# A change to a kernel

A Trainium2 kernel in Tile. Each change is traced through the code before it is run; then its result is given, and at the end why.

## The inputs

The reference program's inputs, by name, type and shape:

~~~text
x: float32 [4096, 512]
adj: int32 [4096, 4096]
L0_gnn_W: float32 [8, 512, 64]
L0_gnn_a: float32 [8, 128, 1]
L1_gnn_W1: float32 [8, 512, 64]
L1_gnn_a1: float32 [8, 128]
L1_gnn_Wo: float32 [512, 512]
L1_gnn_ao: float32 [1024]
L1_gnn_lin1_w: float32 [512, 1024]
L1_gnn_lin1_b: float32 [1024]
L1_gnn_lin2_w: float32 [1024, 512]
L1_gnn_lin2_b: float32 [512]
~~~

## The kernel

This version passes the check below. Parts that the changes do not touch are left out, as marked.

~~~python
# ... lines 1 to 3 stand in the diff
import concourse.tile as tile
from concourse import mybir
from concourse.bass import ts
from concourse.masks import make_identity
from concourse._compat import with_exitstack
F32 = mybir.dt.float32
BF16 = mybir.dt.bfloat16
I32 = mybir.dt.int32
U8 = mybir.dt.uint8
I8 = mybir.dt.int8
AF = mybir.ActivationFunctionType
OP = mybir.AluOpType
AX = mybir.AxisListType
PSUM = bass.MemoryType.PSUM
DRAM = bass.MemoryType.DRAM
P = 128
N = 4096
F = 512
NT = N // P
NB = 512
NBLK = N // NB
NJ = NB // P
FC = F // P
G = 2
MG = 8
HID = 1024
HC = HID // P
HF = F // 2
# ... lines 32 to 34 left out
HS = 8
DM = 64
HN = P // 2
GC = 6
GB = 7
KW = 512
FAR = -1e30
WIDE = 21
# ... lines 43 to 55 left out
class Part:
    def __init__(self, t, lo, hi, last):
        self.t, self.lo, self.hi, self.last = t, lo, hi, last
        top = t * P
        r = 3 if t == 0 else 1
        self.segs = []
        j = lo
        while j < hi:
            lim = min(hi, (j // 1024 + 1) * 1024)
# ... lines 65 to 83 left out
        room = lambda lam: math.ceil((lam + 4.2 * math.sqrt(lam)) / P)
        self.n = room(sum(lams))
        self.chunks = [min(room(lam), self.n) for lam in lams]
        self.blocks = max(self.chunks)
# ... lines 88 to 91 left out
        steps = math.ceil(self.n / GC)
        size = min(max(1, round(self.n / steps / 2)), GC // 2)
        for _ in range(steps - 1):
# ... lines 95 to 105 left out
    cuts = [0, 256, 1024, 2304, N]
# ... lines 107 to 109 left out
    def __init__(self, name, heads, dim, dest_first):
        self.name, self.heads, self.dim, self.dest_first = name, heads, dim, dest_first
        self.aug = heads > 1
        self.width = dim + 1 if self.aug else dim
# ... lines 114 to 131 left out
):
    nc = tc.nc
    st0 = Stage("l0", 8, 64, dest_first=False)
    st1 = Stage("l1", 8, 64, dest_first=True)
    st2 = Stage("l2", 1, 512, dest_first=True)
    const = ctx.enter_context(tc.tile_pool(name="const", bufs=1))
    dram = ctx.enter_context(tc.tile_pool(name="dram", bufs=1, space=DRAM))
# ... lines 139 to 147 left out
    for st in (st0, st1, st2):
        hs = st.heads
        st.h_d = dram.tile([N, hs * st.width], F32, name=f"h_{st.name}")
        st.d_row = dram.tile([hs * NT, P], F32, name=f"drow_{st.name}")
        st.u_row = dram.tile([hs * NT, P], F32, name=f"urow_{st.name}")
        st.v_row = dram.tile([hs * NT, P], F32, name=f"vrow_{st.name}")
        st.s = const.tile([P, hs, NT], F32, name=f"s_{st.name}")
        st.d = const.tile([P, hs, NT], F32, name=f"d_{st.name}")
        st.d2 = const.tile([P, hs, NT], F32, name=f"d2_{st.name}")
# ... lines 157 to 159 left out
    def load_projection(pool, st, w, a):
        hs, dm = st.heads, st.dim
        w_sb = pool.tile([P, FC, hs, dm], F32, name=f"w_{st.name}")
        for c in range(FC):
            nc.sync.dma_start(w_sb[:, c], w[:, ts(c, P), :].rearrange("k f o -> f k o"))
        wa = pool.tile([P, FC, 2, hs], F32, name=f"wa_{st.name}")
        with tc.tile_pool(name=f"wload_{st.name}", bufs=2) as wp:
            for side in range(2):
                ab = wp.tile([P, hs, dm], F32, name="ab")
                nc.sync.dma_start(ab, a[:, ts(side, dm)].partition_broadcast(P))
                at = side if st.dest_first else 1 - side
                for c in range(FC):
                    prod = wp.tile([P, hs, dm], F32, name="prod")
                    nc.vector.tensor_mul(prod, w_sb[:, c], ab)
                    nc.vector.tensor_reduce(wa[:, c, at, :], prod, AX.X, OP.add)
        return w_sb, wa
    def project(sb, ps, st, proj, src, t):
        w_sb, wa = proj
        hs, dm = st.heads, st.dim
        xt = sb.tile([P, FC, P], F32, name="xt")
        pt = ps.tile([P, FC, P], F32, name="pt")
# ... lines 181 to 183 left out
        ph = ps.tile([P, hs, dm], F32, name="ph")
# ... lines 185 to 199 left out
        for lo in range(0, total, P):
# ... lines 201 to 206 left out
    def row_shifts(st, first):
        hs = st.heads
        with tc.tile_pool(name=f"mx_{st.name}", bufs=1) as big, tc.tile_pool(
            name=f"mx2_{st.name}", bufs=2
        ) as sb, tc.tile_pool(name=f"mxp_{st.name}", bufs=2, space=PSUM) as ps:
# ... lines 212 to 226 left out
                    raw = sb.tile([P, N], I32, name="raw")
# ... lines 228 to 261 left out
        cs = pool.tile([P, w], F32, name="cs")
        step = w if w <= 512 else w // 2
        for lo in range(0, w, step):
# ... lines 265 to 272 left out
        tiles = []
# ... lines 274 to 331 left out
        hs, dm, w = st.heads, st.dim, st.width
# ... lines 333 to 381 left out
            xr = sb.tile([P, F], F32, name="xr")
            nc.sync.dma_start(xr, x[ts(b * NJ + j, P), :])
            nc.gpsimd.tensor_add(o[:, j, :], o[:, j, :], xr)
        tiles = [o[:, j, :] for j in range(NJ)]
# ... lines 386 to 391 left out
    with tc.tile_pool(name="pre1", bufs=1) as big, tc.tile_pool(name="pre", bufs=3) as sb, \
            tc.tile_pool(name="prep", bufs=2, space=PSUM) as ps:
        proj = load_projection(big, st0, w0, a0)
        for t in range(NT):
            xr = sb.tile([P, F], F32, name="xr")
            nc.sync.dma_start(xr, x[ts(t, P), :])
            project(sb, ps, st0, proj, xr, t)
    row_shifts(st0, first=True)
    heads_attention(st0, True, st1, (w1, a1), finish0)
    row_shifts(st1, first=False)
    heads_attention(st1, False, st2, (wo, ao), finish1)
    st = st2
    row_shifts(st, first=False)
    with tc.tile_pool(name="big_l2", bufs=1) as big, tc.tile_pool(name="sb_l2", bufs=2) as sb, \
            tc.tile_pool(name="wk_l2", bufs=2) as wk, \
            tc.tile_pool(name="acc_l2", bufs=1, space=PSUM) as pacc, \
            tc.tile_pool(name="ps_l2", bufs=1, space=PSUM) as ps:
# ... lines 409 to 428 left out
        cs = big.tile([P, FC], F32, name="cs")
        nc.vector.tensor_copy(cs, pcs)
        for b in range(NBLK):
# ... lines 432 to 471 left out
                xr = sb.tile([P, F], F32, name="xr")
# ... lines 473 to 480 left out
            tiles = [y[:, j, :] for j in range(NJ)]
# ... lines 482 to 502 left out
):
    nc = tc.nc
    pts = parts()
    for n, p in enumerate(pts):
        p.first = sum(q.n for q in pts[:n])
        p.at = sum(q.blocks for q in pts[:n])
    total = sum(p.n for p in pts)
    blocks_ = sum(p.blocks for p in pts)
    most = max(p.blocks for p in pts)
    longest = max(p.n for p in pts)
    kmax = max(p.k for p in pts)
    widest = max(sum(p.n for p in pts if p.t == t) for t in range(NT))
    const = ctx.enter_context(tc.tile_pool(name="sconst", bufs=1))
    dram = ctx.enter_context(tc.tile_pool(name="sdram", bufs=1, space=DRAM))
# ... lines 517 to 519 left out
    ident_b = const.tile([P, P], BF16, name="s_identb")
# ... lines 521 to 524 left out
    nc.gpsimd.memset(share, 1.0 / N)
    eps = const.tile([P, 1], F32, name="s_eps")
    nc.gpsimd.memset(eps, EPS)
    iota_n = const.tile([P, P], F32, name="iota_n")
    nc.gpsimd.iota(iota_n, [[1, P]], base=0, channel_multiplier=0, allow_small_or_imprecise_dtypes=True)
    half = const.tile([P, 2], F32, name="half")
    nc.gpsimd.memset(half, 0.0)
    for h in range(2):
        nc.gpsimd.memset(half[h * HN : (h + 1) * HN, h : h + 1], 0.5)
    idx = const.tile([P, total], I32, name="idx")
    nl = const.tile([P, total], F32, name="nl")
    hole = const.tile([P, total, 3], BF16, name="hole")
    nc.gpsimd.memset(hole, 0.0)
    s1 = const.tile([P, blocks_ * P], BF16, name="s1")
    class Stage2:
        def __init__(self, name, heads, dim, dest_first):
            self.name, self.heads, self.dim, self.dest_first = name, heads, dim, dest_first
            self.row = F + heads if heads > 1 else F + 2
            self.part = HF + heads // 2
            self.wide = HF + heads
            self.table = dram.tile([N + 1, self.row], F32, name=f"table_{name}")
            self.s = const.tile([P, NT, heads], F32, name=f"ss_{name}")
            self.s3 = const.tile([P, NT, 2, 3, heads], BF16, name=f"s3_{name}")
            self.xparts = const.tile([P, FC, NT], F32, name=f"xparts_{name}")
    st0 = Stage2("t0", 8, 64, dest_first=False)
# ... lines 550 to 556 stand in the diff
            for j in range(2):
                mine = st.w[:, c, j, :HF]
                if hs > 1:
                    nc.sync.dma_start(
                        mine.rearrange("p (k o) -> p k o", o=dm),
                        w[ts(j, hs // 2), ts(c, P), :].rearrange("k f o -> f k o"),
# ... lines 563 to 586 stand in the diff
            nc.tensor.transpose(pt[:, c, :], src[:, ts(c, P)], ident)
        xt = sb.tile([P, FC, P], F32, name="xt")
        for c in range(FC):
            nc.scalar.activation(
# ... lines 591 to 604 stand in the diff
        if hs == 1:
            nc.scalar.copy(hrow[:, 0:1], ones[:n])
        for j, ph in enumerate(halves):
            part = HF + hs // 2 if hs > 1 else HF + j
            at = j * st.part if hs > 1 else 1 + j * HF
            nc.scalar.copy(hrow[:, at : at + part], ph[:n, :part])
        nc.sync.dma_start(st.table[t * P : t * P + n, :], hrow)
        st.hrow = hrow
        if t < NT:
            for j, ph in enumerate(halves):
                m = hs // 2 if hs > 1 else 1 - j
                if m:
                    nc.scalar.copy(st.s[:, t, j * m : (j + 1) * m], ph[:, st.wide - m :])
    def split_s(sb, st, lo, n):
        shape = [P, n, 2, st.heads]
        s2 = sb.tile([P, 8, 2, HS], F32, name="s2")[:, :n, :, : st.heads]
        nc.vector.tensor_tensor(
            s2,
            st.s[:, lo : lo + n, None, :].to_broadcast(shape),
            half[:, None, :, None].to_broadcast(shape),
            op=OP.mult,
        )
        part = st.s3[:, lo : lo + n]
        nc.vector.tensor_copy(part[:, :, :, 0, :], s2)
        nc.vector.tensor_sub(s2, s2, part[:, :, :, 0, :])
        nc.vector.tensor_copy(part[:, :, :, 1, :], s2)
        nc.vector.tensor_sub(part[:, :, :, 2, :], s2, part[:, :, :, 1, :])
    def project_mean(sb, ps, st):
        mean = sb.tile([P, FC], F32, name="mean")
        nc.vector.tensor_reduce(mean, st.xparts, AX.X, OP.add)
        nc.vector.tensor_scalar_mul(mean, mean, 1.0 / N)
        project_out(sb, st, project_in(ps, st, lambda c: mean[:, c : c + 1], 1), NT, 1)
    def mean_of_all_but(pool, ps, st, t):
        rest = pool.tile([P, 2, FC], F32, name="rest_mean")
        for i, (lo, hi) in enumerate(((0, t), (t + 1, NT))):
# ... lines 640 to 645 left out
        halves = project_in(ps, st, lambda c: rest[:, 0, c : c + 1], 1)
# ... lines 647 to 649 left out
        for j, ph in enumerate(halves):
            part = HF + st.heads // 2 if st.heads > 1 else HF + j
# ... lines 652 to 655 left out
        lo = 0 if st.heads > 1 else 1
        mid = st.row // 2
        for a, b in ((lo, mid), (mid, st.row)):
            pm = ps.tile([P, st.wide], F32, name="ph")
# ... lines 660 to 662 left out
    def edge_constants(big):
        frac = big.tile([P, KW], BF16, name="frac")
# ... lines 665 to 668 left out
        places = big.tile([P, N // KW, P], BF16, name="places")
# ... lines 670 to 674 left out
        iota_e = big.tile([P, most * P], F32, name="iota_e")
        nc.gpsimd.iota(iota_e, [[1, most * P]], base=0, channel_multiplier=0, allow_small_or_imprecise_dtypes=True)
        iota_k = big.tile([P, longest, kmax], F32, name="iota_k")
        nc.gpsimd.iota(iota_k, [[-P, longest], [1, kmax]], base=0, channel_multiplier=0, allow_small_or_imprecise_dtypes=True)
        row1 = big.tile([P, 2], F32, name="row1")
        nc.gpsimd.iota(row1, [[0, 2]], base=1, channel_multiplier=1, allow_small_or_imprecise_dtypes=True)
# ... lines 681 to 684 left out
        own_b = big.tile([P, kmax + 2], BF16, name="own_b")
        nc.gpsimd.memset(own_b, 0.0)
        nc.gpsimd.tensor_copy(own_b[:, kmax:], own)
        before = big.tile([P, P], F32, name="before")
        nc.gpsimd.memset(before, 1.0)
        nc.gpsimd.affine_select(
            before, before, pattern=[[1, P]], compare_op=OP.is_gt, fill=0.0, base=0, channel_multiplier=-1
        )
        nc.gpsimd.memset(before[:HN, HN:], 0.0)
        after = big.tile([P, P], F32, name="after")
        nc.gpsimd.memset(after, -1.0)
        nc.gpsimd.affine_select(
            after, after, pattern=[[-1, P]], compare_op=OP.is_ge, fill=0.0, base=0, channel_multiplier=1
        )
        nc.gpsimd.tensor_copy(before[HN:, HN:], after[HN:, HN:])
        values = []
        for i, value in enumerate((-8192.0, 2.0**-14 - 1.0)):
            tile_ = big.tile([P, 1], F32, name=f"value{i}")
            nc.gpsimd.memset(tile_, value)
            values.append(tile_)
        def by_parts(name, of, rows=slice(0, P), rest=None):
            out_ = big.tile([P, len(pts)], F32, name=name)
            if rest is not None:
                nc.gpsimd.memset(out_, rest)
            v = 0
            while v < len(pts):
                e = v
                while e < len(pts) and of(pts[e]) == of(pts[v]):
                    e += 1
                nc.gpsimd.memset(out_[rows, v:e], float(of(pts[v])))
                v = e
            return out_
# ... lines 717 to 734 stand in the diff
        counts = big.tile([P, nv], F32, name="counts")
# ... lines 736 to 782 stand in the diff
            nc.scalar.activation(signs, lst, AF.Sign, bias=under, accum_out=balance)
            deg = degs[:, v : v + 1]
            nc.gpsimd.tensor_scalar(deg, balance, 0.5, k / 2, op0=OP.mult, op1=OP.add)
            sum_ = deg
            if p.lo > 0:
                nc.gpsimd.tensor_add(degsum, degsum, deg)
                sum_ = degsum
            elif not p.last:
                nc.gpsimd.tensor_copy(degsum, deg)
# ... lines 792 to 879 stand in the diff
        nc.vector.tensor_scalar(worst[:, 0:1], worst[:, 0:1], 1.0, None, op0=OP.is_ge)
# ... lines 881 to 888 stand in the diff
        nc.tensor.matmul(pf[:1], worst[:, 0:1], ones, start=True, stop=True)
        nc.vector.tensor_copy(flag, pf[:1])
    def blocks_in(p, lo, m):
        out = []
        for i in range(p.blocks):
            mine = [(g, c - lo) for g, c in enumerate((i, p.off + i)) if i < p.chunks[g] and lo <= c < lo + m]
            if len(mine) == 2:
                out.append((i, slice(0, 2), slice(mine[0][1], mine[1][1] + 1, p.off)))
            elif mine:
                g, c = mine[0]
                out.append((i, slice(g, g + 1), slice(c, c + 1)))
        return out
    class Unit:
        def __init__(self, t, runs, slots):
            self.t, self.runs, self.slots = t, runs, slots
            self.chunks = [c for first, n in runs for c in range(first, first + n)]
            self.n = len(self.chunks)
            self.first = self.last = False
        def cut(self, m):
            (first, n), = self.runs
            one = Unit(self.t, [(first, m)], [[k for k in slots if k < m] for slots in self.slots])
            two = Unit(self.t, [(first + m, n - m)], [[k - m for k in slots if k >= m] for slots in self.slots])
            one.first, two.last = self.first, self.last
            return [one, two]
        def pick(self, a, base=0):
            at = 0
            for first, n in self.runs:
                yield slice(at, at + n), a[:, first - base : first - base + n]
                at += n
# ... lines 918 to 930 left out
    class Attention:
        def __init__(self, st, gp, wk, pacc, ps):
            self.st, self.gp, self.wk, self.pacc, self.ps = st, gp, wk, pacc, ps
            self.s, self.ls, self.acc, self.den, self.seen = {}, {}, {}, {}, {}
# ... lines 935 to 945 left out
        def spread(self, t):
            st, hs = self.st, self.st.heads
            base, n = parts_of(t)[0].first, sum(p.n for p in parts_of(t))
            wide = n > WIDE
            for name, of in (("s", self.s), ("ls", self.ls)):
                of[t] = self.wk.tile(
# ... lines 952 to 1002 left out
                u.wp = self.ps.tile([P, GC, hs], F32, name="wp")
# ... lines 1004 to 1086 left out
        nc.scalar.activation(ex, o, AF.Relu, scale=-1.0)
        nc.scalar.activation(ex, ex, AF.Exp, scale=-1.0)
# ... lines 1089 to 1097 left out
        nc.scalar.activation(r, lg, AF.Exp, scale=-0.5)
# ... lines 1099 to 1104 left out
    def heads_layer(gp, wk, sb, pp, st, nxt, fetch, finish, clear):
        many = [t for i in range(8) for t in (1 + i, NT // 2 - 1 - i)][: NT // 2 - 1]
# ... lines 1107 to 1110 left out
        with tc.tile_pool(name=f"ha_{st.name}", bufs=2, space=PSUM, reuse_waits="tile") as pacc, \
                tc.tile_pool(name=f"hp_{st.name}", bufs=1, space=PSUM, reuse_waits="tile") as one, \
                tc.tile_pool(name=f"hq_{st.name}", bufs=2, space=PSUM, reuse_waits="tile") as ps, \
# ... lines 1114 to 1130 left out
            def norm(t, o, rest):
                rest()
                xt = turn_in(pp, ps, nxt, o, t)
# ... lines 1134 to 1150 left out
            ways, out_ = [], set()
            for i, u in enumerate(units):
                pos = order.index(u.t)
                spread = None
                if u.first and pos + 2 < NT:
# ... lines 1156 to 1158 left out
                if i + 1 < len(units):
                    at.weights(units[i + 1])
                if i == len(units) - 3:
                    mrow = mean_of_all_but(pp, ps, nxt, u.t)
                at.add(u)
                if i + GB < len(units):
                    at.gather(units[i + GB])
                run(split)
                run(rows)
                run(norm)
                if u.first and pos > 0:
                    ways.append((divide, order[pos - 1]))
                    run(divide)
                if spread:
                    spread()
            ways.append((divide, order[-1]))
            while ways:
                for of in (project, rows, split, norm, divide):
                    run(of)
                    if of is rows and len(out_) == NT:
                        finish_mean(ps, nxt, mrow)
    layers = ctx.enter_context(ExitStack())
    late = layers.enter_context(tc.tile_pool(name="late", bufs=1, side="right"))
# ... lines 1182 to 1208 stand in the diff
    pp = layers.enter_context(tc.tile_pool(name="lp", bufs=2, side="right", reuse_waits="tile"))
    more = layers.enter_context(tc.tile_pool(name="lg", bufs=GB - GT, side="right", reuse_waits="tile"))
    turns = [0]
    def gp():
        turns[0] += 1
        return (keep if (turns[0] - 1) % GB < GT else more).tile([P, GC, F + HS], F32, name="g")
    def fetch0(t):
        xr = sb.tile([P, F], F32, name="xr", bufs=3)
        nc.sync.dma_start(xr, x[ts(t, P), :])
        return xr
    def finish0(o, t, xr):
        nc.vector.tensor_add(o, o, xr)
        norm = layernorm(sb, o)
        def rest():
            norm()
            nc.sync.dma_start(x1_d[ts(t, P), :], o)
        return rest
    heads_layer(gp, wk, sb, pp, st0, st1, fetch0, finish0, True)
    heads_layer(gp, wk, sb, pp, st1, st2, lambda t: None, lambda o, t, _: elu(sb, o), False)
    layers.close()
    with tc.tile_pool(name="tb", bufs=1, side="right", reuse_waits="tile") as big, \
            tc.tile_pool(name="ta", bufs=2, space=PSUM, reuse_waits="tile") as pacc, \
            tc.tile_pool(name="tp", bufs=1, space=PSUM, reuse_waits="tile") as ps, tc.manual_schedule():
        few = NT - 12
        blocks = [[NT - 1, NT - 2], [NT - 3 - i for i in range(NJ)]]
        blocks += [[1 + b, few // 2 - b, few // 2 + 1 + b, few - b] for b in range(few // NJ)]
# ... lines 1235 to 1240 left out
        at = Attention(st2, lambda: keep.tile([P, GC, F + HS], F32, name="g"), wk, pacc, ps)
# ... lines 1242 to 1256 left out
        def turn(t, o):
# ... lines 1258 to 1263 left out
            pt = ps.tile([P, FC, P], F32, name="pt")
# ... lines 1265 to 1267 left out
            if j == nb - 1:
                per = HC // nb
# ... lines 1270 to 1291 left out
            xr = sb.tile([P, F], F32, name="xr", bufs=3)
# ... lines 1293 to 1309 left out
        for last, block in zip(blocks, blocks[1:]):
            chunks = sum(u.n for u in units if u.t in block)
            pace.update((t, 2 * len(last) / chunks) for t in block)
        due, folded = 0.0, None
        for i, u in enumerate(units):
            if i == 2:
                pb = ps.tile([P, HC], F32, name="pt")
# ... lines 1317 to 1359 left out
    full = nc.values_load(flag[0:1, 0:1], min_val=0, max_val=P, skip_runtime_bounds_check_because="a sum of 128 zeros and ones")
    with tc.If(full > 0):
        dense_path(tc, x, adj, adj_t, *rest)
def kernel(**inputs):
# ... lines 1364 to 1383 left out
    arrays, args = {}, []
    for name, a in host.items():
        a = np.ascontiguousarray(a)
        arrays[f"in_{name}_dram"] = a
        args.append(
            nc.dram_tensor(f"in_{name}_dram", a.shape, mybir.dt.from_np(a.dtype), kind="ExternalInput").ap()
# ... lines 1390 to 1395 left out
~~~

## The check

Each version is built for the chip and then run in the instruction-level simulator with its race detector on. The run must end, and the outputs must be finite and agree with the reference within bounds. A version can fail by a data race, a semaphore race, a deadlock, NaN or inf, wrong values, a read of memory that it has not written, or a refusal by the build. The simulator fills memory that was never written with NaN and refuses most reads of bytes that still belong to an earlier tile. Tile gives a tile its slot at its first write; tiles of one tag take their slots in the order in which the code first writes them, while other ready work may be reordered; a deadlock over slots is found when the kernel is built.

## Change 1, to the kernel above

~~~diff
--- before.py
+++ after.py
@@ -1,3 +1,5 @@
+import heapq
+import itertools
 import math
 from contextlib import ExitStack
 import concourse.bass as bass
@@ -550,7 +552,7 @@
     st1 = Stage2("t1", 8, 64, dest_first=True)
     st2 = Stage2("t2", 1, 512, dest_first=True)
     x1_d = dram.tile([N, F], F32, name="sx1_d")
-    def load_projection(pool, st, w, a):
+    def load_projection(pool, sb, st, w, a):
         hs, dm = st.heads, st.dim
         st.w = pool.tile([P, FC, 2, st.wide], F32, name=f"sw_{st.name}")
         for c in range(FC):
@@ -563,24 +565,27 @@
                     )
                 else:
                     nc.sync.dma_start(mine, w[0, ts(c, P), ts(j, HF)])
-        with tc.tile_pool(name=f"swload_{st.name}", bufs=2) as wp:
-            for side in range(2):
-                ab = wp.tile([P, hs, dm], F32, name="sab")
-                nc.sync.dma_start(ab, a[:, ts(side, dm)].partition_broadcast(P))
-                d = (side == 1) == st.dest_first
-                for c in range(FC):
-                    prod = wp.tile([P, 2, HF], F32, name="sprod")
-                    nc.gpsimd.tensor_mul(
-                        prod, st.w[:, c, :, :HF], ab.rearrange("p h d -> p (h d)").rearrange("p (j f) -> p j f", j=2)
-                    )
-                    if hs > 1:
-                        at = HF if d else HF + hs // 2
-                        nc.vector.tensor_reduce(
-                            st.w[:, c, :, at : at + hs // 2],
-                            prod.rearrange("p j (h d) -> p j h d", d=dm), AX.X, OP.add,
-                        )
-                    else:
-                        nc.vector.tensor_reduce(st.w[:, c, int(d), HF:], prod, AX.XY, OP.add)
+        def products(side, c, ab):
+            prod = sb.tile([P, 2, HF], F32, name="sprod")
+            nc.gpsimd.tensor_mul(
+                prod, st.w[:, c, :, :HF], ab.rearrange("p h d -> p (h d)").rearrange("p (j f) -> p j f", j=2)
+            )
+            return lambda: sums(side, c, prod)
+        def sums(side, c, prod):
+            d = (side == 1) == st.dest_first
+            if hs > 1:
+                at = HF if d else HF + hs // 2
+                nc.vector.tensor_reduce(
+                    st.w[:, c, :, at : at + hs // 2],
+                    prod.rearrange("p j (h d) -> p j h d", d=dm), AX.X, OP.add,
+                )
+            else:
+                nc.vector.tensor_reduce(st.w[:, c, int(d), HF:], prod, AX.XY, OP.add)
+        for side in range(2):
+            ab = sb.tile([P, 8 * 64], F32, name="sab", bufs=1).rearrange("p (h d) -> p h d", d=dm)
+            nc.sync.dma_start(ab, a[:, ts(side, dm)].partition_broadcast(P))
+            for c in range(FC):
+                yield lambda: products(side, c, ab)
     def turn_in(sb, ps, st, src, t):
         pt = ps.tile([P, FC, P], F32, name="pt", tag="ph")
         for c in range(FC):
@@ -591,14 +596,22 @@
                 xt[:, c, :], pt[:, c, :], AF.Copy, accum_out=st.xparts[:, c, t : t + 1]
             )
         return xt
+    def project_half(ps, st, columns, j, n=P):
+        ph = ps.tile([P, st.wide], F32, name="ph")
+        for c in range(FC):
+            nc.tensor.matmul(ph[:n], columns(c), st.w[:, c, j], start=(c == 0), stop=(c == FC - 1))
+        return ph
     def project_in(ps, st, columns, n=P):
-        halves = []
-        for j in range(2):
-            ph = ps.tile([P, st.wide], F32, name="ph")
-            for c in range(FC):
-                nc.tensor.matmul(ph[:n], columns(c), st.w[:, c, j], start=(c == 0), stop=(c == FC - 1))
-            halves.append(ph)
-        return halves
+        return [project_half(ps, st, columns, j, n) for j in range(2)]
+    def part_out(st, hrow, ph, j, t, n=P):
+        hs = st.heads
+        part = HF + hs // 2 if hs > 1 else HF + j
+        at = j * st.part if hs > 1 else 1 + j * HF
+        nc.scalar.copy(hrow[:n, at : at + part], ph[:n, :part])
+        if t < NT:
+            m = hs // 2 if hs > 1 else 1 - j
+            if m:
+                nc.scalar.copy(st.s[:, t, j * m : (j + 1) * m], ph[:, st.wide - m :])
     def project_out(sb, st, halves, t, n=P):
         hs = st.heads
         hrow = sb.tile([P, F + HS], F32, name="hrow")[:n, : st.row]
@@ -717,18 +730,42 @@
         others = slice(HN, P)
         mids = by_parts("mids", lambda p: 0.5 - p.chunks[1] * P, others, 0.5)
         ends_at = by_parts("ends_at", lambda p: -p.n * P, others, 0.0)
-        return frac, places, iota_e, iota_k, row1, own_b, before, values, mids, ends_at, by_parts
-    def signs_of(sb, t, pieces=1):
-        raw = sb.tile([P, N], I32, name="raw", bufs=2)
-        sg = sb.tile([P, N], BF16, name="sg")
-        w = N // pieces
-        for i in range(pieces):
-            nc.sync.dma_start(raw[:, ts(i, w)], adj[ts(t, P), ts(i, w)])
-        for i in range(pieces):
-            nc.scalar.activation(sg[:, ts(i, w)], raw[:, ts(i, w)], AF.Sign)
-        return sg
-    def find_edges(big, sb, ps, pk, constants, sg, beside):
-        frac, places, iota_e, iota_k, row1, own_b, before, (less, under), mids, ends_at, by_parts = constants
+        rooms = {
+            "k": by_parts("room_k", lambda p: p.k - 0.5),
+            "n": by_parts("room_n", lambda p: p.chunks[0] * P),
+            "all": by_parts("room", lambda p: p.n * P),
+        }
+        nc.gpsimd.memset(rooms["n"][HN:], 2.0 * N * longest)
+        return frac, places, iota_e, iota_k, row1, own_b, before, values, mids, ends_at, rooms
+    class Clock:
+        def __init__(self):
+            self.now, self.due, self.count, self.spare, self.idle = 0.0, [], 0, 0.0, []
+        def later(self, delay, fn, *args):
+            self.count += 1
+            heapq.heappush(self.due, (self.now + delay, self.count, fn, args))
+        def tick(self, cost):
+            end = self.now + cost
+            self.spare = min(self.spare + 0.92 * cost, 2.5)
+            while True:
+                if self.due and self.due[0][0] <= end:
+                    at, _, fn, args = heapq.heappop(self.due)
+                    self.now = max(self.now, at)
+                    fn(*args)
+                elif self.idle and self.spare > 0 and self.idle[0][0] <= end:
+                    at, cost_, fn, args = self.idle.pop(0)
+                    self.now = max(self.now, at)
+                    self.spare -= cost_
+                    fn(*args)
+                else:
+                    break
+            self.now = end
+        def drain(self):
+            while self.due or self.idle:
+                self.spare = 1.0
+                self.tick(1.0)
+    HW = N // 2
+    def find_edges(big, sb, ps, pk, constants, clock, between):
+        frac, places, iota_e, iota_k, row1, own_b, before, (less, under), mids, ends_at, rooms = constants
         nv = len(pts)
         over = big.tile([P, 4, nv], F32, name="over")
         degs = big.tile([P, nv], F32, name="degs")
@@ -736,47 +773,54 @@
         starts = big.tile([P, nv], F32, name="starts")
         ends = big.tile([P, nv], F32, name="ends")
         degsum = big.tile([P, 1], F32, name="degsum")
-        places_of = []
-        for v, p in enumerate(pts):
-            t, k, c0, nch = p.t, p.k, p.first, p.n
-            if t > 0:
-                sg = signs_of(sb, t)
-            size = sum(8 * r for _, _, r in p.segs)
-            cand = sb.tile([P, size], F32, name="cand", bufs=1 if t == 0 else 2, tag="cand0" if t == 0 else "cand")
-            at = 0
+        heavy = [v for v, p in enumerate(pts) if p.t < 8]
+        light = [v for v, p in reversed(list(enumerate(pts))) if p.t >= 8]
+        turns_ = [light.pop(0)]
+        while heavy or light:
+            turns_ += heavy[:1] + light[:2]
+            heavy, light = heavy[1:], light[2:]
+        assert sorted(turns_) == list(range(nv))
+        tiles = []
+        for v in turns_:
+            if pts[v].t not in tiles:
+                tiles.append(pts[v].t)
+        windows = []
+        for v in turns_:
+            p = pts[v]
             for w0_ in range(p.lo // 1024 * 1024, p.hi, 1024):
-                a, b = max(w0_, p.lo), min(w0_ + 1024, p.hi)
-                key = pk.tile([P, 1024], F32, name="key")
-                for j in [a] + list(range((a // KW + 1) * KW, b, KW)):
-                    e, w = min(b, (j // KW + 1) * KW), j // KW
-                    out_ = key[:, j - w0_ : e - w0_]
-                    nc.tensor.matmul(out_, ident_b, sg[:, j:e], start=True, stop=False)
-                    nc.tensor.matmul(out_, places[:, w], frac[:, j - w * KW : e - w * KW], start=False, stop=True)
-                for j, n, r in p.segs:
-                    if not a <= j < b:
-                        continue
-                    part = key[:, j - w0_ : j - w0_ + n]
-                    for i in range(r):
-                        nc.vector.max(out=cand[:, at : at + 8], in_=part)
-                        if i < r - 1:
-                            left = sb.tile([P, 256], F32, name="left")[:, :n]
-                            nc.vector.match_replace(
-                                out=left, in_to_replace=cand[:, at : at + 8], in_values=part, imm_value=-1.0
-                            )
-                            part = left
-                        at += 8
-            r8 = 8 * p.segs[0][2]
-            skip = sum(n <= r8 for _, n, _ in p.segs)
-            last = cand.rearrange("p (s e) -> p s e", e=r8)[:, skip:, r8 - 1]
-            nc.vector.tensor_reduce(over[:, 0, v : v + 1], last, AX.X, OP.max)
-            lst = sb.tile([P, kmax], F32, name="lst")[:, :k]
-            for i in range(k // 8):
-                nc.vector.max(out=lst[:, ts(i, 8)], in_=cand)
-                if i < k // 8 - 1:
-                    nc.vector.match_replace(
-                        out=cand, in_to_replace=lst[:, ts(i, 8)], in_values=cand, imm_value=-1.0
-                    )
-            qs = sb.tile([P, kmax + 1], F32, name="qs")[:, : k + 1]
+                windows.append((v, w0_, max(w0_, p.lo), min(w0_ + 1024, p.hi)))
+        raws, sgs, keys = {}, {}, {}
+        def load(t, h, pieces=1):
+            raw = sb.tile([P, HW], I32, name="raw", bufs=4)
+            w = HW // pieces
+            for i in range(pieces):
+                nc.sync.dma_start(raw[:, ts(i, w)], adj[ts(t, P), h * HW + i * w : h * HW + (i + 1) * w])
+            raws[t, h] = raw
+        def sign(t, h, pieces=1):
+            raw = raws.pop((t, h))
+            name, bufs = ("sg0", 2) if t == 0 else ("sg", 4)
+            sg = sgs[t, h] = sb.tile([P, HW], BF16, name=name, bufs=bufs)
+            w = HW // pieces
+            for i in range(pieces):
+                nc.scalar.activation(sg[:, ts(i, w)], raw[:, ts(i, w)], AF.Sign)
+            if stream:
+                load(*stream.pop(0))
+        def fill(i):
+            if i >= len(windows):
+                return
+            v, w0_, a, b = windows[i]
+            key = keys[i] = pk.tile([P, 1024], F32, name="key")
+            for j in [a] + list(range((a // KW + 1) * KW, b, KW)):
+                e, w = min(b, (j // KW + 1) * KW), j // KW
+                out_ = key[:, j - w0_ : e - w0_]
+                sg = sgs[pts[v].t, j // HW]
+                nc.tensor.matmul(out_, ident_b, sg[:, j % HW : j % HW + e - j], start=True, stop=False)
+                nc.tensor.matmul(out_, places[:, w], frac[:, j - w * KW : e - w * KW], start=False, stop=True)
+            clock.spare -= 0.86 * (b - a) / 1024
+        def front(v, lst):
+            p = pts[v]
+            k = p.k
+            qs = sb.tile([P, kmax + 1], F32, name="qs", bufs=3)[:, : k + 1]
             nc.scalar.activation(qs[:, :k], lst, AF.Identity, bias=less, scale=8192.0)
             signs = sb.tile([P, kmax], F32, name="signs")[:, :k]
             balance = sb.tile([P, 1], F32, name="balance")
@@ -792,88 +836,174 @@
             if p.last:
                 mean = sb.tile([P, 3], F32, name="mean_of")
                 nc.gpsimd.tensor_scalar(mean[:, 0:1], sum_, 0.5, None, op0=OP.is_lt)
+                nc.gpsimd.tensor_add(counts[:, v : v + 1], deg, mean[:, 0:1])
                 nc.gpsimd.tensor_scalar(mean[:, 1:2], sum_, 0.5, None, op0=OP.is_gt)
                 nc.gpsimd.tensor_scalar(mean[:, 2:3], sum_, 0.5, float(N), op0=OP.is_lt, op1=OP.mult)
                 nc.gpsimd.tensor_mul(qs[:, 0:1], qs[:, 0:1], mean[:, 1:2])
                 nc.gpsimd.tensor_add(qs[:, 0:1], qs[:, 0:1], mean[:, 2:3])
-                nc.gpsimd.tensor_add(counts[:, v : v + 1], deg, mean[:, 0:1])
             else:
                 nc.gpsimd.tensor_copy(counts[:, v : v + 1], deg)
-            deg = counts[:, v : v + 1]
-            def place(v=v, p=p, k=k, c0=c0, nch=nch, qs=qs, deg=deg):
-                prs = ps.tile([P, 1], F32, name="prs", tag="small")
-                nc.tensor.matmul(prs, before, deg, start=True, stop=True)
-                nc.scalar.activation(qs[:, k:], prs, AF.Identity, bias=ends_at[:, v : v + 1], scale=-1.0)
-                lim = sb.tile([P, 1], F32, name="lim")
-                nc.gpsimd.tensor_sub(lim, deg, mids[:, v : v + 1])
-                first = starts[:, v : v + 1]
-                nc.scalar.activation(first, prs, AF.Identity, bias=mids[:, v : v + 1], scale=-1.0)
-                nc.scalar.activation(ends[:, v : v + 1], prs, AF.Identity, bias=lim)
-                wide = p.blocks * P
-                here = s1[:, p.at * P : p.at * P + wide]
-                sides = sb.tile([P, 2, most * P], BF16, name="sides")[:, :, :wide]
-                nc.scalar.activation(sides[:, 0], iota_e[:, :wide], AF.Sign, bias=first)
-                nc.scalar.activation(sides[:, 1], iota_e[:, :wide], AF.Sign, bias=ends[:, v : v + 1], scale=-1.0)
-                nc.gpsimd.tensor_add(here, sides[:, 0], sides[:, 1])
-                rhs = sb.tile([P, 2 * (kmax + 2)], BF16, name="rhs")[:, : 2 * (k + 2)].rearrange("p (h w) -> p h w", h=2)
-                rest = sb.tile([P, 2 * (kmax + 1)], BF16, name="rest")[:, : 2 * (k + 1)].rearrange("p (h w) -> p h w", h=2)
-                q2 = sb.tile([P, 2 * (kmax + 1)], F32, name="q2")[:, : 2 * (k + 1)].rearrange("p (h w) -> p h w", h=2)
-                shape = [P, 2, k + 1]
-                for h in range(2):
-                    nc.scalar.activation(rhs[:, h, : k + 1], qs, AF.Copy, scale=half[:, h : h + 1])
-                nc.gpsimd.tensor_mul(q2, qs[:, None, :].to_broadcast(shape), half[:, :, None].to_broadcast(shape))
-                nc.gpsimd.tensor_sub(rest, q2, rhs[:, :, : k + 1])
-                nc.gpsimd.tensor_copy(rhs[:, :, k + 1], row1)
-                per = 512 // (k + 2)
-                for lo in range(0, nch, per):
-                    m = min(per, nch - lo)
-                    pl = ps.tile([P, m, k + 2], F32, name="pl")
-                    nc.tensor.matmul(
-                        pl, ident_b, own_b[:, None, kmax - k :].to_broadcast([P, m, k + 2]), start=True, stop=False
+            lim = sb.tile([P, 1], F32, name="lim")
+            nc.gpsimd.tensor_sub(lim, counts[:, v : v + 1], mids[:, v : v + 1])
+            clock.later(2.2, middle, v, qs, lim)
+        def middle(v, qs, lim):
+            p = pts[v]
+            k = p.k
+            prs = ps.tile([P, 1], F32, name="prs", tag="small")
+            nc.tensor.matmul(prs, before, counts[:, v : v + 1], start=True, stop=True)
+            clock.spare -= 0.5
+            nc.scalar.activation(qs[:, k:], prs, AF.Identity, bias=ends_at[:, v : v + 1], scale=-1.0)
+            first = starts[:, v : v + 1]
+            nc.scalar.activation(first, prs, AF.Identity, bias=mids[:, v : v + 1], scale=-1.0)
+            nc.scalar.activation(ends[:, v : v + 1], prs, AF.Identity, bias=lim)
+            wide = p.blocks * P
+            here = s1[:, p.at * P : p.at * P + wide]
+            sides = sb.tile([P, 2, most * P], BF16, name="sides", bufs=1)[:, :, :wide]
+            nc.scalar.activation(sides[:, 0], iota_e[:, :wide], AF.Sign, bias=first)
+            nc.scalar.activation(sides[:, 1], iota_e[:, :wide], AF.Sign, bias=ends[:, v : v + 1], scale=-1.0)
+            rhs = sb.tile([P, 2 * (kmax + 2)], BF16, name="rhs", bufs=3)[:, : 2 * (k + 2)].rearrange("p (h w) -> p h w", h=2)
+            rest = sb.tile([P, 2 * (kmax + 1)], BF16, name="rest", bufs=3)[:, : 2 * (k + 1)].rearrange("p (h w) -> p h w", h=2)
+            q2 = sb.tile([P, 2 * (kmax + 1)], F32, name="q2")[:, : 2 * (k + 1)].rearrange("p (h w) -> p h w", h=2)
+            shape = [P, 2, k + 1]
+            for h in range(2):
+                nc.scalar.activation(rhs[:, h, : k + 1], qs, AF.Copy, scale=half[:, h : h + 1])
+            nc.gpsimd.tensor_mul(q2, qs[:, None, :].to_broadcast(shape), half[:, :, None].to_broadcast(shape))
+            nc.gpsimd.tensor_copy(rhs[:, :, k + 1], row1)
+            nc.gpsimd.tensor_add(here, sides[:, 0], sides[:, 1])
+            nc.gpsimd.tensor_sub(rest, q2, rhs[:, :, : k + 1])
+            per = 512 // (k + 2)
+            for lo in range(0, p.n, per):
+                clock.later(1.8 + 4.5e-3 * wide, queue, v, rhs, rest, lo, per)
+        waiting, using = [], []
+        def queue(*what):
+            waiting.append(what)
+            if not using:
+                using.append(1)
+                back(*waiting.pop(0))
+        def back(v, rhs, rest, lo, per):
+            p = pts[v]
+            k, c0, nch = p.k, p.first, p.n
+            m = min(per, nch - lo)
+            pl = ps.tile([P, m, k + 2], F32, name="pl")
+            nc.tensor.matmul(
+                pl, ident_b, own_b[:, None, kmax - k :].to_broadcast([P, m, k + 2]), start=True, stop=False
+            )
+            last = None
+            for block, groups, chunks in blocks_in(p, lo, m):
+                for of, w in ((rhs, k + 2), (rest, k + 1)):
+                    if last:
+                        nc.tensor.matmul(*last, start=False, stop=False)
+                    clock.spare -= 0.14
+                    last = pl[:, chunks, :w], s1[:, ts(p.at + block, P)], of[:, groups, :w]
+            nc.tensor.matmul(*last, start=False, stop=True)
+            cs = slice(c0 + lo, c0 + lo + m)
+            nc.scalar.copy(nl[:, cs], pl[:, :, k + 1])
+            nc.gpsimd.tensor_scalar(hole[:, cs, 0], nl[:, cs], -0.5, FAR, op0=OP.is_lt, op1=OP.mult)
+            kk = None
+            if k >= 100:
+                kk = sb.tile([P, longest], F32, name="kk")[:, :m]
+                nc.scalar.copy(kk, pl[:, :, k])
+            clock.later(1.6, pick, v, lo, per, pl, kk)
+        def pick(v, lo, per, pl, kk):
+            p = pts[v]
+            k, c0, nch = p.k, p.first, p.n
+            m = min(per, nch - lo)
+            cs = slice(c0 + lo, c0 + lo + m)
+            src = sb.tile([P, longest], F32, name="src")[:, :m]
+            sel = sb.tile([P, 512], F32, name="sel", bufs=1)[:, : m * k].rearrange("p (m k) -> p m k", k=k)
+            if kk is None:
+                shape = [P, m, k]
+                nc.vector.tensor_tensor(
+                    sel, iota_k[:, lo : lo + m, :k], pl[:, :, k : k + 1].to_broadcast(shape), op=OP.is_equal
+                )
+                nc.vector.tensor_tensor(sel, sel, pl[:, :, :k], op=OP.mult)
+                nc.vector.tensor_reduce(src, sel, AX.X, OP.add)
+                cost = 0.2 + 2.6e-3 * m * k
+            else:
+                for c in range(m):
+                    nc.vector.scalar_tensor_tensor(
+                        sel[:, c], iota_k[:, lo + c, :k], kk[:, c : c + 1], pl[:, c, :k],
+                        op0=OP.is_equal, op1=OP.mult, accum_out=src[:, c : c + 1],
                     )
-                    last = None
-                    for block, groups, chunks in blocks_in(p, lo, m):
-                        for of, w in ((rhs, k + 2), (rest, k + 1)):
-                            if last:
-                                nc.tensor.matmul(*last, start=False, stop=False)
-                            last = pl[:, chunks, :w], s1[:, ts(p.at + block, P)], of[:, groups, :w]
-                    nc.tensor.matmul(*last, start=False, stop=True)
-                    cs = slice(c0 + lo, c0 + lo + m)
-                    nc.scalar.copy(nl[:, cs], pl[:, :, k + 1])
-                    nc.gpsimd.tensor_scalar(hole[:, cs, 0], nl[:, cs], -0.5, FAR, op0=OP.is_lt, op1=OP.mult)
-                    src = sb.tile([P, longest], F32, name="src")[:, :m]
-                    sel = sb.tile([P, 512], F32, name="sel")[:, : m * k].rearrange("p (m k) -> p m k", k=k)
-                    if k < 100:
-                        shape = [P, m, k]
-                        nc.vector.tensor_tensor(
-                            sel, iota_k[:, lo : lo + m, :k], pl[:, :, k : k + 1].to_broadcast(shape), op=OP.is_equal
-                        )
-                        nc.vector.tensor_tensor(sel, sel, pl[:, :, :k], op=OP.mult)
-                        nc.vector.tensor_reduce(src, sel, AX.X, OP.add)
-                    else:
-                        kk = sb.tile([P, longest], F32, name="kk")[:, :m]
-                        nc.scalar.copy(kk, pl[:, :, k])
-                        for c in range(m):
-                            nc.vector.scalar_tensor_tensor(
-                                sel[:, c], iota_k[:, lo + c, :k], kk[:, c : c + 1], pl[:, c, :k],
-                                op0=OP.is_equal, op1=OP.mult, accum_out=src[:, c : c + 1],
+                cost = 0.35 * m
+            past = sb.tile([P, longest], F32, name="past")[:, :m]
+            nc.gpsimd.tensor_scalar(past, nl[:, cs], -0.5, 2.0 * N, op0=OP.is_lt, op1=OP.mult)
+            nc.gpsimd.tensor_add(past, past, src)
+            nc.gpsimd.tensor_copy(idx[:, cs], past)
+            busy[0] += cost
+            if waiting:
+                clock.later(0.4, back, *waiting.pop(0))
+            else:
+                using.pop()
+        busy = [0.0]
+        def tick(cost):
+            clock.tick(cost + busy[0])
+            busy[0] = 0.0
+        signed = []
+        for g, (v, _, a, _) in enumerate(windows):
+            if (pts[v].t, a // HW) not in [x[1:] for x in signed]:
+                signed.append((g, pts[v].t, a // HW))
+        stream = [x[1:] for x in signed]
+        cuts = [4, 2]
+        for j in range(4):
+            load(*stream.pop(0), *cuts[j : j + 1])
+        for j in range(2):
+            sign(*signed.pop(0)[1:], cuts[j])
+        between(-1)
+        while signed[0][0] <= 3:
+            sign(*signed.pop(0)[1:])
+        fill(0)
+        fill(1)
+        i = 0
+        for n, v in enumerate(turns_):
+            p = pts[v]
+            k = p.k
+            size = sum(8 * r for _, _, r in p.segs)
+            many = p.t == 0
+            cand = sb.tile([P, size], F32, name="cand", bufs=1 if many else 2, tag="cand0" if many else "cand")
+            at = 0
+            while i < len(windows) and windows[i][0] == v:
+                _, w0_, a, b = windows[i]
+                key = keys.pop(i)
+                for j, n_, r in p.segs:
+                    if not a <= j < b:
+                        continue
+                    part = key[:, j - w0_ : j - w0_ + n_]
+                    for q in range(r):
+                        nc.vector.max(out=cand[:, at : at + 8], in_=part)
+                        tick(0.09 + n_ / 960)
+                        if q < r - 1:
+                            left = sb.tile([P, 256], F32, name="left")[:, :n_]
+                            nc.vector.match_replace(
+                                out=left, in_to_replace=cand[:, at : at + 8], in_values=part, imm_value=-1.0
                             )
-                    past = sb.tile([P, longest], F32, name="past")[:, :m]
-                    nc.gpsimd.tensor_scalar(past, nl[:, cs], -0.5, 2.0 * N, op0=OP.is_lt, op1=OP.mult)
-                    nc.gpsimd.tensor_add(past, past, src)
-                    nc.gpsimd.tensor_copy(idx[:, cs], past)
-            places_of.append(place)
-            if len(places_of) > 1:
-                places_of.pop(0)()
-            if v == 0:
-                beside(-1)
-            if p.last:
-                beside(t)
-        places_of.pop(0)()
-        nc.vector.tensor_tensor(over[:, 1], degs, by_parts("room_k", lambda p: p.k - 0.5), op=OP.is_gt)
-        groups = by_parts("room_n", lambda p: p.chunks[0] * P)
-        nc.gpsimd.memset(groups[HN:], 2.0 * N * longest)
-        nc.vector.tensor_tensor(over[:, 2], ends, groups, op=OP.is_gt)
+                            part = left
+                            tick(0.21 + n_ / 960)
+                        at += 8
+                fill(i + 2)
+                i += 1
+                while signed and signed[0][0] <= i + 3:
+                    sign(*signed.pop(0)[1:])
+            r8 = 8 * p.segs[0][2]
+            skip = sum(n_ <= r8 for _, n_, _ in p.segs)
+            last = cand.rearrange("p (s e) -> p s e", e=r8)[:, skip:, r8 - 1]
+            nc.vector.tensor_reduce(over[:, 0, v : v + 1], last, AX.X, OP.max)
+            tick(0.1)
+            lst = sb.tile([P, kmax], F32, name="lst")[:, :k]
+            for q in range(k // 8):
+                nc.vector.max(out=lst[:, ts(q, 8)], in_=cand)
+                if q < k // 8 - 1:
+                    nc.vector.match_replace(
+                        out=cand, in_to_replace=lst[:, ts(q, 8)], in_values=cand, imm_value=-1.0
+                    )
+                    tick(0.3 + size / 480)
+                else:
+                    tick(0.1 + size / 960)
+            front(v, lst)
+            between(n)
+        clock.drain()
+        nc.vector.tensor_tensor(over[:, 1], degs, rooms["k"], op=OP.is_gt)
+        nc.vector.tensor_tensor(over[:, 2], ends, rooms["n"], op=OP.is_gt)
         nc.vector.tensor_scalar(over[:, 3], starts, 0.75, None, op0=OP.is_gt)
         worst = big.tile([P, 2], F32, name="worst")
         nc.vector.tensor_reduce(worst[:, 0:1], over, AX.XY, OP.max)
@@ -881,8 +1011,8 @@
         pt = ps.tile([P, nv], F32, name="pt_n", tag="small")
         nc.tensor.matmul(pt[:1], ones, counts, start=True, stop=True)
         full = big.tile([1, nv], F32, name="full")
-        nc.vector.tensor_tensor(full, pt[:1], by_parts("room", lambda p: p.n * P)[:1], op=OP.is_gt)
-        nc.gpsimd.memset(worst[:, 1:2], 0.0)
+        nc.vector.tensor_tensor(full, pt[:1], rooms["all"][:1], op=OP.is_gt)
+        nc.vector.memset(worst[:, 1:2], 0.0)
         nc.vector.tensor_reduce(worst[:1, 1:2], full, AX.X, OP.max)
         nc.vector.tensor_add(worst[:, 0:1], worst[:, 0:1], worst[:, 1:2])
         pf = ps.tile([P, 1], F32, name="prs", tag="small")
@@ -1182,27 +1312,65 @@
     with ExitStack() as pools:
         big = pools.enter_context(tc.tile_pool(name="eb", bufs=1))
         sb = pools.enter_context(tc.tile_pool(name="es", bufs=2))
-        sg0 = signs_of(sb, 0, 8)
-        constants = edge_constants(big)
         ps = pools.enter_context(tc.tile_pool(name="ep", bufs=1, space=PSUM))
         pp = pools.enter_context(tc.tile_pool(name="eq", bufs=2, space=PSUM))
         pk = pools.enter_context(tc.tile_pool(name="ek", bufs=2, space=PSUM))
-        def beside(t):
-            if t < 0:
-                load_projection(big, st0, w0, a0)
+        pools.enter_context(tc.manual_schedule())
+        constants = edge_constants(big)
+        clock = Clock()
+        def weigh(steps):
+            def step(after):
+                if after:
+                    after()
+                make = next(steps, None)
+                after = make and make()
+                if after:
+                    clock.later(gap[0], step, after)
+            step(None)
+        gap = [1.4]
+        xrs = {}
+        def ask0(t):
+            if t < NT:
+                xrs[t] = sb.tile([P, F], F32, name="xr")
+                nc.sync.dma_start(xrs[t], x[ts(t, P), :])
+        def turn0(t):
+            xt = turn_in(sb, pp, st0, xrs.pop(t), t)
+            ask0(t + 2)
+            clock.idle.append((clock.now + 2.0, 1.95, half0, (t, xt, 0)))
+        def half0(t, xt, j):
+            ph = project_half(pp, st0, lambda c: xt[:, c, :], j)
+            clock.later(1.5, out0, t, ph, j)
+            if j == 0:
+                clock.idle.append((clock.now + 0.5, 1.95, half0, (t, xt, 1)))
+        def out0(t, ph, j):
+            if j == 0:
+                clock.hrow = sb.tile([P, F + HS], F32, name="hrow")
+            part_out(st0, clock.hrow, ph, j, t)
+            if j == 0:
                 return
-            xr = sb.tile([P, F], F32, name="xr")
-            nc.sync.dma_start(xr, x[ts(t, P), :])
-            xt = turn_in(sb, pp, st0, xr, t)
-            project_out(sb, st0, project_in(pp, st0, lambda c: xt[:, c, :]), t)
+            nc.sync.dma_start(st0.table[ts(t, P), :], clock.hrow)
             if t % 8 == 7:
-                split_s(sb, st0, t - 7, 8)
-            if t == 8:
-                load_projection(late, st1, w1, a1)
-            if t == 16:
-                load_projection(late, st2, wo, ao)
-        find_edges(big, sb, ps, pk, constants, sg0, beside)
-        project_mean(sb, pp, st0)
+                clock.later(0.5, split_s, sb, st0, t - 7, 8)
+            if t == NT - 1:
+                clock.later(0.5, project_mean, sb, pp, st0)
+            else:
+                clock.idle.append((clock.now, 1.2, turn0, (t + 1,)))
+        def between(n):
+            if n < 0:
+                clock.w0 = load_projection(big, sb, st0, w0, a0)
+                first = next(clock.w0)
+                clock.w0 = itertools.chain([first], clock.w0)
+            if n == 0:
+                weigh(clock.w0)
+                clock.later(11.0, ask0, 0)
+                clock.later(11.0, ask0, 1)
+                clock.idle.append((clock.now + 14.0, 1.2, turn0, (0,)))
+            if n == 14:
+                gap[0] = 4.0
+                weigh(load_projection(late, sb, st1, w1, a1))
+            if n == 24:
+                weigh(load_projection(late, sb, st2, wo, ao))
+        find_edges(big, sb, ps, pk, constants, clock, between)
     keep = ctx.enter_context(tc.tile_pool(name="lk", bufs=GT, reuse_waits="tile"))
     wk = ctx.enter_context(tc.tile_pool(name="lw", bufs=3, reuse_waits="tile"))
     sb = ctx.enter_context(tc.tile_pool(name="ls", bufs=2, reuse_waits="tile"))
~~~

### Trace

1. Hunks in order, no judgement.
   - Imports `heapq` and `itertools`.
   - `load_projection` becomes a generator over `sb`. Pool `swload_*` goes; `sab` has bufs=1, and `sprod` takes the default 2.
   - New `project_half` and `part_out`; `project_in` is rewritten.
   - `edge_constants` returns `rooms`. `signs_of` is gone, `Clock` is new, and `HW` = 2048.
   - `find_edges` is reordered by `turns_`. `raw` is now half a row with bufs=4, `sg` bufs=4, `sg0` bufs=2, `key` [P,1024] in `pk`. `place` is split into `front`, `middle`, `back` and `pick`.
   - `worst[:, 1:2]` is now set by VectorE.
   - The caller enters `tc.manual_schedule()` and drives `turn0`, `half0`, `out0` and `weigh`.

2. With a manual schedule the code's order is taken as the instruction order. Semaphores still come from recorded accesses. A fault would therefore be a slot retaken before an old tile's last use in code order, a read placed before its write, or a wrong value. Each delayed tile needs this test.

3. Generator closures. Does `yield lambda: products(side, c, ab)` bind late? `step` does `make = next(steps, None)` and then `make and make()` with no advance between, so `side`, `c` and `ab` are current. The first lambda is drawn in `between(-1)` and put back by `itertools.chain([first], clock.w0)`. The generator stays suspended at side 0, c 0 until it is called. `sums(side, c, prod)` closes over locals of `products`, which are fixed. Closed.

4. `sab`, one slot. Side 1's tile is made on the fifth `next`. By then `after()` has run and all four `products` of side 0 are emitted, so the old tile has no later reader. Two generators could overlap, one from n == 14 and one from n == 24. The first needs 8 steps of 4.0, which is 32 clock units. A turn over a full row spends at least 4096/960, about 4.3, on its max operations, plus the list rounds. Ten such turns exceed 42. Short parts belong to tile 0 by `cuts = [0, 256, 1024, 2304, N]` if those lines mean that; they are left out. They go one per three turns from n = 1, so all four are past by n = 10. No overlap.

5. Weights before use. `weigh(clock.w0)` starts at X and its last `sums` comes at X + 8·1.4 = X + 11.2. `turn0(0)` is idle work from X + 14, and `half0` comes at least 2.0 later. All of `st0.w` is written first. `st1.w` and `st2.w` are finished at the latest in `clock.drain()`, before `heads_layer`. The slices `HF if d else HF + hs // 2` equal the old ones.

6. Raw halves. `stream` and `signed` have the same order. Four loads fill the four slots. Each `sign` pops one raw, emits its reads, and only then calls `load(*stream.pop(0))`, whose slot is the one just read. `cuts` gives pieces of 512 and 1024 columns to the first two loads, and the first two signs use the same numbers. The columns `h * HW + i * w` are right.

7. Does `fill` find its sign? Initially `while signed[0][0] <= 3` covers windows 0 to 3, and `fill(0)` and `fill(1)` follow. In trip i, `fill(i + 2)` runs when signs with g ≤ i + 3 exist. Then i rises and signs up to i + 3 follow. Past the end, `fill` returns. A 1024 window never crosses 2048, and `j % HW` with width e − j stays in the half.

8. `sg` slots. `turns_` begins with the last light part (four windows if it is a whole row: h0 at 0, h1 at 2). A heavy part and two light ones come next. Tile 0's part [0,256) is window 4, then 5 to 8, 9 to 12, and [256,1024) is window 13, which reads half 0 again. That half is in `sg0`, with two slots for exactly two halves, so it persists. For other tiles a half serves two consecutive windows, and signing runs two windows past the filled ones. A fifth `sg` therefore replaces one whose fills are long emitted. If another heavy tile were cut inside a half, four light halves would come between and the slot would be taken too soon. Lines 107 to 109, which would tell, are left out. The printed `r = 3 if t == 0` and the tag `cand0` for tile 0 only point to tile 0 as the only split one, but do not prove it.

9. `key` and PSUM. `key` is two banks, two slots, 4 banks. `small` and `pl` take one each and `ph` takes two, for 8. `fill(i + 2)` retakes key i's slot after every `nc.vector.max` and `match_replace` on it has been emitted. `per = 512 // (k + 2)` keeps `pl` within the 2 KiB bank. The groups inside a key keep to one 512-column chunk each, with `start=True` on the first of two matmuls.

10. `degsum` under the interleaving. It is written when `p.lo > 0` or `not p.last`. Whole-row parts have lo 0 and are last, so they leave it alone. Heavy parts keep their order, so sums accumulate correctly. `counts` is written in `front` in either branch before `lim` and before `middle` reads it. All v in range(nv) are covered by the assert.

11. `front` to `middle`. `qs` has 3 slots, `lim` 2, and the delay is 2.2. A turn is normally far longer. Even the smallest, [0,256), spends at least three maxes and two replaces (about 2) plus k/8 list rounds of more than 0.3. At most one or two are pending.

12. `rhs` and `rest`, 3 slots, read until the last `back`. `using` lets one `pl` live at a time: `back`, `pick` after 1.6, next `back` 0.4 later. The order is FIFO. A part with k near 112 has per = 4, so twelve chunks take three rounds, about 6 clock units plus queue delay. A reuse comes three parts later, usually with two whole-row light parts between (11 or more units). The exact n and k are set in left-out lines, so the margin looks good without being certain. `pl` itself is always read by `pick` before the next `back`, and `kk` has two slots for one live tile.

13. Values in `back` and `pick`. `here` is emitted in `middle` before any `back`. The product chain ends with `last` and `stop=True`, as before. `rhs[:, :, k + 1]` is written before `queue`. GpSimd touches only `nl`, `src`, `past` and `sides`, all SBUF, as the Trainium skill's page on PSUM requires. VectorE's `tensor_tensor` with PSUM takes one PSUM input (`pl`), the other in SBUF.

14. Projection side. `ph` tiles: `pt` is consumed at once in `turn_in`. `half0` j=0 is followed by j=1 at least 0.5 later, and the next `turn0` is queued only from `out0` j=1. Two slots suffice. `hrow` is created at j=0 and sent at j=1: columns 0 to 259 and 260 to 519 are both written, and `row` is 520. `xr` has two slots, and `ask0(t + 2)` follows the reads of t. `project_mean` runs 0.5 after the last `out0`, with all `xparts` columns written.

15. The clock ends. `drain` gives `spare = 1.0` each round and advances time, so idle and due work both finish, before the `over` tests. `rooms` is filled in `edge_constants`; `worst[:, 1:2]` on VectorE precedes the reduce into it.

16. Space. `raw` stays 32 KiB. The sign tiles go from 16 to 24 KiB. Against this, `sel` loses 2 KiB, `sides` one copy, and `swload` 8 KiB becomes 6. `qs`, `rhs` and `rest` each gain one small copy. Growth is a few KiB at most; the total cannot be formed.

17. Weighing. No fault follows from printed lines. The riskiest access is the re-read of tile 0's half 0 across other tiles' signs, closed by `name, bufs = ("sg0", 2) if t == 0 else ("sg", 4)`. What remains is slot pressure on `rhs`/`rest` and a possible split of another heavy tile, either of which would show as a deadlock at the build. The forecast is a pass.

Verdict before the run: it passes the check (chance of passing: 77 in 100).

### Result

The version passed the check.

## Why change 1 passed

A near version deadlocked:

~~~text
DeadlockException: Deadlock detected!
Tile pt_5084 (needed by I-5085, InstMatmult from kernel.py::592) is waiting for a slot of tag 'ph' of pool 'eq' (bufs=2); all of that tag's slots are held by ph_5072, ph_5077.
If the tiles on a line above must be live at the same time, raise bufs= for their tag or give some of them another tag.
  line 1535, in kernel: with tile.TileContext(nc) as tc:
~~~

From that version to this one (the hunks that bear on the fault; 3 others are left out):

~~~diff
--- before.py
+++ after.py
@@ -604,4 +604,13 @@
     def project_in(ps, st, columns, n=P):
         return [project_half(ps, st, columns, j, n) for j in range(2)]
+    def part_out(st, hrow, ph, j, t, n=P):
+        hs = st.heads
+        part = HF + hs // 2 if hs > 1 else HF + j
+        at = j * st.part if hs > 1 else 1 + j * HF
+        nc.scalar.copy(hrow[:n, at : at + part], ph[:n, :part])
+        if t < NT:
+            m = hs // 2 if hs > 1 else 1 - j
+            if m:
+                nc.scalar.copy(st.s[:, t, j * m : (j + 1) * m], ph[:, st.wide - m :])
     def project_out(sb, st, halves, t, n=P):
         hs = st.heads
@@ -1311,25 +1329,31 @@
             step(None)
         gap = [1.4]
-        def turn0(t, xr):
-            xt = turn_in(sb, pp, st0, xr, t)
-            clock.idle.insert(0, (clock.now + 2.0, 1.95, one0, (t, xt)))
-        def one0(t, xt):
-            a_ = project_half(pp, st0, lambda c: xt[:, c, :], 0)
-            clock.idle.insert(0, (clock.now + 1.0, 1.95, two0, (t, xt, a_)))
-        def two0(t, xt, a_):
-            b_ = project_half(pp, st0, lambda c: xt[:, c, :], 1)
+        xrs = {}
+        def ask0(t):
+            if t < NT:
+                xrs[t] = sb.tile([P, F], F32, name="xr")
+                nc.sync.dma_start(xrs[t], x[ts(t, P), :])
+        def turn0(t):
+            xt = turn_in(sb, pp, st0, xrs.pop(t), t)
             ask0(t + 2)
-            clock.later(1.5, out0, t, a_, b_)
-        def out0(t, a_, b_):
-            project_out(sb, st0, [a_, b_], t)
+            clock.idle.append((clock.now + 2.0, 1.95, half0, (t, xt, 0)))
+        def half0(t, xt, j):
+            ph = project_half(pp, st0, lambda c: xt[:, c, :], j)
+            clock.later(1.5, out0, t, ph, j)
+            if j == 0:
+                clock.idle.append((clock.now + 0.5, 1.95, half0, (t, xt, 1)))
+        def out0(t, ph, j):
+            if j == 0:
+                clock.hrow = sb.tile([P, F + HS], F32, name="hrow")
+            part_out(st0, clock.hrow, ph, j, t)
+            if j == 0:
+                return
+            nc.sync.dma_start(st0.table[ts(t, P), :], clock.hrow)
             if t % 8 == 7:
                 clock.later(0.5, split_s, sb, st0, t - 7, 8)
             if t == NT - 1:
                 clock.later(0.5, project_mean, sb, pp, st0)
-        def ask0(t):
-            if t < NT:
-                xr = sb.tile([P, F], F32, name="xr")
-                nc.sync.dma_start(xr, x[ts(t, P), :])
-                clock.idle.append((clock.now + 3.0, 1.2, turn0, (t, xr)))
+            else:
+                clock.idle.append((clock.now, 1.2, turn0, (t + 1,)))
         def between(n):
             if n < 0:
@@ -1339,6 +1363,7 @@
             if n == 0:
                 weigh(clock.w0)
-                clock.later(12.5, ask0, 0)
-                clock.later(12.5, ask0, 1)
+                clock.later(11.0, ask0, 0)
+                clock.later(11.0, ask0, 1)
+                clock.idle.append((clock.now + 14.0, 1.2, turn0, (0,)))
             if n == 14:
                 gap[0] = 4.0
~~~

The tightest place is tag `ph` of pool `eq`: two slots, shared by the transpose tile `pt` and both projection halves. Each tile here is freed only when its last reader has finished. `turn_in` reads `pt` at once, but each half is read in `out0`, 1.5 clock units after its matmuls.

The printed code keeps the next tile away with `clock.idle.append((clock.now, 1.2, turn0, (t + 1,)))`. This runs only in `out0` for j == 1, after both `part_out` calls, and `turn0, (0,)` is seeded just once. When `turn0(t + 1)` asks for `pt`, both halves of t are already read.

The near version queued `turn0` from `ask0`, two tiles ahead. After `two0` made the second half, the next `turn0` could already be due in `idle`, while `out0` still had 1.5 to wait. `one0` and `two0` each cost 1.95, so `spare` must be refilled first. If `drain` was as printed, each round sets it to 1.0 and the tick raises it to 1.92, so `turn0` can start in the round after `two0`, before the 1.5 are over. The message fits: `pt_5084` waits while `ph_5072` and `ph_5077`, likely `a_` and `b_` of one tile, hold both slots. Their readers came later in the order.

The deciding rule comes from the message: tiles of a tag that are live together may not exceed its `bufs`. That the emitted order binds here is inferred from `tc.manual_schedule()` and this result.

The trace in hindsight. The forecast was right. Step 14 decided it: the next `turn0` "is queued only from `out0` j=1", so two slots suffice.

Step 11 is false in "k/8 list rounds of more than 0.3": the last round costs 0.1 + size/960, which is 0.3 for size 192; only the others cost more, 0.7. Step 13 is false in "GpSimd touches only `nl`, `src`, `past` and `sides`": it also writes `hole`, `idx`, `rest`, `q2`, `rhs` and `here`, and reads `qs`, all in SBUF.

Steps 4, 8, 11 and 12 leaned on left-out lines for segments, cuts, k and n. Step 2 guessed the builder's order rule. The pass settles those slot doubts at the build and in the simulator only; nothing ran on a chip.

To carry over. When emission is moved onto a hand-made clock under a manual schedule, count for each tag the tiles whose last reader is still queued at the moment the next tile of that tag is first written; where they already fill the tag's `bufs`, queue the next producer only after readers that free a slot, or raise `bufs` or use another tag.
